# A change to a kernel

A Trainium2 kernel in Tile. Each change is traced through the code before it is run; then its result is given, and at the end why.

## The inputs

The reference program's inputs, by name, type and shape:

~~~text
x: float32 [4, 1024, 512]
ctx_1024: float32 [4, 1024, 512]
L0_xattn_Wq: float32 [512, 512]
L0_xattn_Wk: float32 [512, 512]
L0_xattn_Wv: float32 [512, 512]
L0_xattn_bv: float32 [512]
L0_xattn_Wo: float32 [512, 512]
L0_xattn_bo: float32 [512]
L0_ffn_controller: float32 [512, 32, 4]
L0_ffn_f1: float32 [512, 32, 4, 32]
L0_ffn_bias: float32 [32, 4, 32]
L0_ffn_f2: float32 [32, 4, 32, 512]
~~~

## The kernel

This version passes the check below.

~~~python
import math
from collections import deque
from contextlib import ExitStack
import concourse.bass as bass
import concourse.tile as tile
from concourse import mybir
from concourse.bass import ds, ts
from concourse.masks import make_identity
from concourse._compat import with_exitstack
F32 = mybir.dt.float32
BF16 = mybir.dt.bfloat16
AF = mybir.ActivationFunctionType
ALU = mybir.AluOpType
AX = mybir.AxisListType
PSUM = bass.MemoryType.PSUM
P = 128
EPS = 1e-5
NEG = -3.0e38
def layernorm_stats(nc, pool, x, n, eps_exp):
    stats = pool.tile([P, n, 6], F32, tag="ln_stats", name="ln_stats")
    mv = pool.tile([P, n, 2], F32, tag="ln_mv", name="ln_mv")
    rstd = pool.tile([P, n], F32, tag="ln_rstd", name="ln_rstd")
    for i in range(n):
        nc.vector.bn_stats(stats[:, i, :], x[:, i, :])
        nc.vector.bn_aggr(mv[:, i, :], stats[:, i, :])
    nc.vector.tensor_scalar_add(rstd, mv[:, :, 1], EPS)
    nc.gpsimd.tensor_tensor(rstd, rstd, eps_exp[:, :n], ALU.pow)
    return mv, rstd
@with_exitstack
def attention_phase(ctx: ExitStack, tc, consts, x, ctxT, wqT, wkT, wvT, bv, woT, bo, x2_dram):
    nc = tc.nc
    ident, ident16, mhalf = consts
    B, D, S = ctxT.shape
    HD = 32
    NC = D // P
    NT = S // P
    R = P // HD
    HS = 512
    scale = 1.0 / math.sqrt(HD)
    NU = B * NC
    wpool = ctx.enter_context(tc.tile_pool(name="attn_w", bufs=1))
    cpool = ctx.enter_context(tc.tile_pool(name="attn_ctx", bufs=3))
    kvpool = ctx.enter_context(tc.tile_pool(name="attn_kv", bufs=3))
    qpool = ctx.enter_context(tc.tile_pool(name="attn_q", bufs=2))
    ppool = ctx.enter_context(tc.tile_pool(name="attn_p", bufs=7))
    apool = ctx.enter_context(tc.tile_pool(name="attn_acc", bufs=3))
    spool = ctx.enter_context(tc.tile_pool(name="attn_small", bufs=2))
    opool = ctx.enter_context(tc.tile_pool(name="attn_out", bufs=2))
    ps_s = ctx.enter_context(tc.tile_pool(name="ps_s", bufs=3, space=PSUM))
    ps_av = ctx.enter_context(tc.tile_pool(name="ps_av", bufs=1, space=PSUM))
    ps_m = ctx.enter_context(tc.tile_pool(name="ps_m", bufs=1, space=PSUM))
    weights = {}
    def load_weight(key, src):
        w = wpool.tile([P, NC, D], F32, tag=f"w_{key}", name=f"w_{key}")
        nc.sync.dma_start(w, src.rearrange("(c p) n -> p c n", p=P))
        weights[key] = w
    cts, xnTs = {}, {}
    def load_ctx(b, half):
        ct = cpool.tile([P, NC, HS], F32, tag="ct", name=f"ct_{b}_{half}")
        nc.sync.dma_start(ct, ctxT[b, :, ts(half, HS)].rearrange("(c p) t -> p c t", p=P))
        cts[b, half] = ct
    x_t = x.rearrange("b (h t p) d -> b h p t d", p=P, t=4)
    def ln_steps(b):
        held = {}
        def begin(half):
            if half == 0:
                xnTs[b] = qpool.tile([P, NC, S], F32, tag="xnT", name=f"xnT_{b}", bufs=1)
            xt = qpool.tile([P, 4, D], F32, tag="xt", name=f"xt_{b}_{half}", bufs=1)
            nc.sync.dma_start(xt, x_t[b, half])
            held[half] = (xt, *layernorm_stats(nc, spool, xt, 4, mhalf))
        def step(t):
            half, i = divmod(t, 4)
            if i == 0:
                begin(half)
            xt, mv, rstd = held[half]
            xn = qpool.tile([P, D], F32, tag="xn", name=f"xn_{b}_{t}")
            nc.vector.tensor_scalar(
                xn, xt[:, i, :], mv[:, i, 0:1], rstd[:, i : i + 1], ALU.subtract, ALU.mult
            )
            px = ps_m.tile([P, NC, P], F32, tag="pm", name=f"px_{b}_{t}")
            for c in range(NC):
                nc.tensor.transpose(px[:, c, :], xn[:, ts(c, P)], ident)
            nc.scalar.copy(xnTs[b][:, :, ts(t, P)], px)
        return [lambda t=t: step(t) for t in range(NT)]
    ks, vs, qs = {}, {}, {}
    def kq_steps(u):
        b, hc = divmod(u, NC)
        def k_step(half):
            if half == 0:
                ks[u] = kvpool.tile([P, S], F32, tag="kT", name=f"kT_{u}")
            pk = ps_m.tile([P, HS], F32, tag="pm", name=f"pk_{u}_{half}")
            for c in range(NC):
                nc.tensor.matmul(
                    pk, lhsT=weights["k"][:, c, ts(hc, P)], rhs=cts[b, half][:, c, :],
                    start=(c == 0), stop=(c == NC - 1),
                )
                yield
            nc.scalar.copy(ks[u][:, ts(half, HS)], pk)
        def q_step(half):
            if half == 0:
                qs[u] = kvpool.tile([P, S], F32, tag="qT", name=f"qT_{u}")
            pq = ps_m.tile([P, HS], F32, tag="pm", name=f"pq_{u}_{half}")
            for c in range(NC):
                nc.tensor.matmul(
                    pq, lhsT=weights["q"][:, c, ts(hc, P)], rhs=xnTs[b][:, c, ts(half, HS)],
                    start=(c == 0), stop=(c == NC - 1),
                )
                yield
            nc.scalar.activation(qs[u][:, ts(half, HS)], pq, AF.Copy, scale=scale)
        return [q_step(0), k_step(0), q_step(1), k_step(1)]
    def v_steps(u):
        b, hc = divmod(u, NC)
        def v_step(half):
            if half == 0:
                vs[u] = kvpool.tile([P, NT, P], F32, tag="v", name=f"v_{u}", bufs=2)
            pv = ps_m.tile([P, 4, P], F32, tag="pm", name=f"pv_{u}_{half}")
            for t in range(4):
                for c in range(NC):
                    nc.tensor.matmul(
                        pv[:, t, :], lhsT=cts[b, half][:, c, ts(t, P)],
                        rhs=weights["v"][:, c, ts(hc, P)],
                        start=(c == 0), stop=(c == NC - 1),
                    )
                yield
            nc.vector.tensor_tensor(
                vs[u][:, ts(half, 4), :], pv,
                bv_sb[:, ts(hc, P)].unsqueeze(1).to_broadcast([P, 4, P]), ALU.add,
            )
        return [v_step(0), v_step(1)]
    atTs = {}
    def o_steps(b):
        def o_step(t):
            xt = opool.tile([P, D], F32, tag="xr", name=f"xr_{b}_{t}")
            nc.sync.dma_start(xt, x[b, ts(t, P), :])
            nc.gpsimd.tensor_tensor(xt, xt, bo_sb, ALU.add)
            po = ps_m.tile([P, D], F32, tag="pm", name=f"po_{b}_{t}")
            for c in range(NC):
                nc.tensor.matmul(
                    po, lhsT=atTs[b * NC + c][:, ts(t, P)], rhs=weights["o"][:, c, :],
                    start=(c == 0), stop=(c == NC - 1),
                )
                yield
            x2 = opool.tile([P, D], F32, tag="x2", name=f"x2_{b}_{t}")
            nc.vector.tensor_tensor(x2, po, xt, ALU.add)
            nc.gpsimd.dma_start(x2_dram[ds(b * S + t * P, P), :], x2)
        return [o_step(t) for t in range(NT)]
    masks = []
    for name, base in (("first", 0), ("strict", -1)):
        m = wpool.tile([P, P], BF16, tag=f"mask_{name}", name=f"mask_{name}")
        nc.gpsimd.memset(m, 0.0)
        nc.gpsimd.affine_select(
            out=m, in_=m, compare_op=ALU.is_ge, fill=NEG, base=base,
            pattern=[[-(P + 2), P]], channel_multiplier=P + 1,
        )
        masks.append(m)
    ones16 = wpool.tile([P, P], BF16, tag="ones16", name="ones16")
    nc.gpsimd.memset(ones16, 1.0)
    pick = wpool.tile([P, 4, HD], F32, tag="pick", name="pick")
    spread = wpool.tile([P, 4, P], F32, tag="spread", name="spread")
    nc.gpsimd.memset(pick, 0.0)
    for g in range(4):
        for m in range(g, HD, 4):
            nc.gpsimd.memset(pick[:, g, m : m + 1], 1.0)
        nc.vector.tensor_copy(
            spread[:, g, :].rearrange("p (r m) -> p r m", m=HD),
            ident.rearrange("p (r m) -> p r m", m=HD)[:, :, g : g + 1].to_broadcast([P, R, HD]),
        )
    mxs_tiles = []
    for n in range(2):
        m = wpool.tile([P, 4, R, HD], BF16, tag=f"mxs{n}", name=f"mxs{n}")
        nc.vector.memset(m, 0.0)
        mxs_tiles.append(m)
    nms, mxTs = {}, {}
    pieces = [(i, c0, min(HS, (i + 1) * P - c0)) for i in range(NT) for c0 in range(0, (i + 1) * P, HS)]
    def score_piece(u, k):
        i, c0, n = pieces[k]
        kT, qT = ks[u], qs[u]
        half = i // 4
        if (u, half) not in nms:
            nms[u, half] = spool.tile([P, 2, 4, R], F32, tag=f"nm{half}", name=f"nm_{u}_{half}")
        nm = nms[u, half]
        scs = [
            ps_s.tile([P, 2, HS], F32, tag="sc", name=f"sc_{u}_{k}_{g}") for g in range(2)
        ]
        diag = c0 + n == (i + 1) * P
        for r in range(R):
            rr = ds(r * HD, HD)
            nc.tensor.matmul(
                scs[r // 2][:, r % 2, :n], lhsT=qT[rr, ts(i, P)], rhs=kT[rr, ds(c0, n)],
                start=True, stop=not diag,
            )
        if diag:
            for r in range(R):
                nc.tensor.matmul(
                    scs[r // 2][:, r % 2, ds(n - P, P)], lhsT=ident16,
                    rhs=masks[0 if i == 0 else 1], start=False, stop=True,
                )
        for g in range(2):
            nc.vector.tensor_reduce(
                nm[:, c0 // HS, i % 4, ts(g, 2)], scs[g][:, :, :n], AX.X, ALU.max, negate=True
            )
    def split_maxima(u, half):
        nm = nms.pop((u, half))
        if half == 1:
            nc.vector.tensor_tensor(nm[:, 0], nm[:, 0], nm[:, 1], ALU.min)
        mxs = mxs_tiles[half]
        n = nm[:, 0]
        nc.vector.tensor_copy(mxs[:, :, :, 0], n)
        rest = spool.tile([P, 4, R], F32, tag="rest", name=f"rest_{u}_{half}")
        nc.vector.tensor_tensor(rest, n, mxs[:, :, :, 0], ALU.subtract)
        nc.vector.tensor_copy(mxs[:, :, :, 1], rest)
        nc.vector.tensor_tensor(rest, rest, mxs[:, :, :, 1], ALU.subtract)
        nc.vector.tensor_copy(mxs[:, :, :, 2], rest)
        pt = ps_m.tile([P, 4, P], BF16, tag="pm", name=f"pmx_{u}_{half}")
        for i in range(4):
            nc.tensor.transpose(pt[:, i, :], mxs[:, i].rearrange("p r m -> p (r m)"), ident16)
        mxT = spool.tile([P, HS], BF16, tag=f"mxT{half}", name=f"mxT_{u}_{half}")
        nc.vector.tensor_copy(mxT, pt.rearrange("p i q -> p (i q)"))
        mxTs[u, half] = mxT
    blocks = [(h, j) for h in range(2) for j in range(4 * (h + 1))]
    prs, accs, avs = {}, {}, {}
    def first_query(h, j):
        return max(0, j - 4 * h) * P
    def key_block(u, k):
        h, j = blocks[k]
        kT, qT, mxT = ks[u], qs[u], mxTs[u, h]
        q0 = first_query(h, j)
        n = HS - q0
        scs = [
            ps_s.tile([P, 2, HS], F32, tag="sc", name=f"st_{u}_{k}_{g}") for g in range(2)
        ]
        for r in range(R):
            rr = ds(r * HD, HD)
            nc.tensor.matmul(
                scs[r // 2][:, r % 2, :n], lhsT=kT[rr, ts(j, P)],
                rhs=qT[rr, ds(h * HS + q0, n)], start=True, stop=False,
            )
        for r in range(R):
            rr = ds(r * HD, HD)
            nc.tensor.matmul(
                scs[r // 2][:, r % 2, :n], lhsT=ones16[rr, :], rhs=mxT[rr, ds(q0, n)],
                start=False, stop=True,
            )
        prs[u, k] = []
        for g in range(2):
            pr = ppool.tile([P, 2, HS], F32, tag="pr", name=f"pr_{u}_{k}_{g}")
            nc.scalar.activation(pr[:, :, :n], scs[g][:, :, :n], AF.Exp)
            if j >= 4 * h:
                d = pr[:, :, :P]
                nc.gpsimd.affine_select(
                    out=d, in_=d, compare_op=ALU.is_ge, fill=0.0, base=0 if j == 0 else -1,
                    pattern=[[0, 2], [P + 1, P]], channel_multiplier=-(P + 2),
                )
            prs[u, k].append(pr)
        for g, engine in ((0, nc.vector), (1, nc.gpsimd)):
            pr = prs[u, k][g]
            if j == 1:
                acc = apool.tile([P, 2, HS], F32, tag="acc", name=f"acc_{u}_{h}_{g}")
                accs[u, h, g] = acc
                before = prs[u, k - 1][g]
                if q0:
                    engine.tensor_copy(acc[:, :, :q0], before[:, :, :q0])
                engine.tensor_tensor(acc[:, :, q0:], before[:, :, q0:], pr[:, :, :n], ALU.add)
            elif j > 1:
                acc = accs[u, h, g][:, :, q0:]
                engine.tensor_tensor(acc, acc, pr[:, :, :n], ALU.add)
    def weigh_values(u, k):
        h, j = blocks[k]
        q0 = first_query(h, j)
        last = 4 * (h + 1) - 1
        if j == 0:
            avs[u, h] = ps_av.tile([P, HS], F32, tag="av", name=f"av_{u}_{h}")
        pr = prs[u, k]
        for r in range(R):
            rr = ds(r * HD, HD)
            nc.tensor.matmul(
                avs[u, h][rr, q0:], lhsT=vs[u][:, j, rr], rhs=pr[r // 2][:, r % 2, : HS - q0],
                start=(j == 0), stop=(j == last),
            )
        if j == last:
            raw = opool.tile([P, HS], F32, tag="raw", name=f"raw_{u}_{h}")
            nc.scalar.copy(raw, avs.pop((u, h)))
            avs[u, h] = raw
        if k:
            prs.pop((u, k - 1), None)
    def normalize(u, h):
        pd = ps_m.tile([P, P], F32, tag="pm", name=f"pd_{u}_{h}")
        for g in range(4):
            for r in range(R):
                nc.tensor.matmul(
                    pd[ds(r * HD, HD), :], lhsT=pick[:, g, :],
                    rhs=accs[u, h, r // 2][:, r % 2, ts(g, P)],
                    start=(g == 0), stop=(g == 3),
                )
        rd = spool.tile([P, P], F32, tag="rd", name=f"rd_{u}_{h}")
        nc.vector.reciprocal(rd, pd)
        yield True
        pb = ps_m.tile([P, 4, P], F32, tag="pm", name=f"pb_{u}_{h}")
        for g in range(4):
            nc.tensor.matmul(pb[:, g, :], lhsT=spread[:, g, :], rhs=rd, start=True, stop=True)
        if h == 0:
            atTs[u] = opool.tile([P, S], F32, tag="atT", name=f"atT_{u}", bufs=5)
        nc.vector.tensor_tensor(
            atTs[u][:, ts(h, HS)], avs.pop((u, h)), pb.rearrange("p g q -> p (g q)"), ALU.mult
        )
    fill, due = deque(), deque()
    def run(steps):
        for step in steps:
            if callable(step):
                step()
            else:
                for _ in step:
                    pass
    def some(count):
        if due and next(due[0], None) is None:
            due.popleft()
        while count > 0 and fill:
            step = fill[0]
            if callable(step):
                fill.popleft()()
                count -= 1
            else:
                try:
                    next(step)
                    count -= 1
                except StopIteration:
                    fill.popleft()
    load_weight("q", wqT)
    ln0 = ln_steps(0)
    run(ln0[:1])
    load_ctx(0, 0)
    load_weight("k", wkT)
    load_ctx(0, 1)
    load_weight("v", wvT)
    bv_sb = wpool.tile([P, D], F32, tag="bv", name="bv_sb")
    nc.sync.dma_start(bv_sb, bv.partition_broadcast(P))
    bo_sb = wpool.tile([P, D], F32, tag="bo", name="bo_sb")
    nc.sync.dma_start(bo_sb, bo.partition_broadcast(P))
    load_weight("o", woT)
    run(ln0[1:])
    run(kq_steps(0))
    STEPS = len(blocks)
    LAG = 2
    pending = deque()
    for u in range(-1, NU):
        b, hc = divmod(u, NC)
        todo = []
        if u >= 0:
            if hc == 0 and b > 0:
                todo += o_steps(b - 1)
        if u + 1 < NU:
            todo += v_steps(u + 1)
        if u + 2 < NU:
            todo += kq_steps(u + 2)
        if hc == 1 and b + 1 < B and u >= 0:
            todo += ln_steps(b + 1)
            load_ctx(b + 1, 0)
        if hc == 2 and b + 1 < B and u >= 0:
            load_ctx(b + 1, 1)
        fill.extend(todo)
        weight = sum(1 if callable(t) else 4 for t in todo)
        given = 0
        for k in range(STEPS):
            if u + 1 < NU:
                score_piece(u + 1, k)
                if k == 4:
                    split_maxima(u + 1, 0)
            share = weight * (k + 1) // STEPS - given
            some(share)
            given += share
            if u >= 0:
                if k == 1 and (u, 1) not in mxTs:
                    split_maxima(u, 1)
                key_block(u, k)
            if len(pending) > LAG - 1:
                pending.popleft()()
            if u >= 0:
                def after(u=u, k=k):
                    weigh_values(u, k)
                    h, j = blocks[k]
                    if j == 4 * (h + 1) - 1:
                        due.append(normalize(u, h))
                pending.append(after)
        run(fill)
        fill.clear()
    while pending:
        pending.popleft()()
    while due:
        some(0)
    run(o_steps(B - 1))
@with_exitstack
def ffn_phase(ctx: ExitStack, tc, consts, x2_dram, ctrl, f1, biasT, f2, tie, out, y_dram):
    nc = tc.nc
    ident, _, mhalf = consts
    N, D = x2_dram.shape
    ES, F, T = 128, 32, 32
    G = N // T
    NT = N // P
    NC = D // P
    NQ = ES // 4
    GH = G // 2
    keep = ctx.enter_context(tc.tile_pool(name="ffn_keep", bufs=1))
    permT = keep.tile([ES, N], F32, tag="permT", name="permT")
    inner = keep.tile([P, NQ, G], F32, tag="inner", name="inner")
    bias_sb = keep.tile([P, NQ], F32, tag="bias", name="bias_sb")
    nc.sync.dma_start(bias_sb, biasT)
    with ExitStack() as first:
        rows = first.enter_context(tc.tile_pool(name="ffn_rows", bufs=1))
        xn = rows.tile([P, NT, D], F32, tag="xn2", name="xn2")
        perm = rows.tile([P, NT, ES], F32, tag="perm", name="perm")
        with ExitStack() as routing:
            rpool = routing.enter_context(tc.tile_pool(name="ffn_route", bufs=2))
            rw = routing.enter_context(tc.tile_pool(name="ffn_route_w", bufs=1))
            ps_x = routing.enter_context(tc.tile_pool(name="ps_x", bufs=3, space=PSUM))
            ps_l = routing.enter_context(tc.tile_pool(name="ps_l", bufs=2, space=PSUM))
            ctrl_sb = rw.tile([P, NC, ES], F32, tag="ctrl", name="ctrl_sb")
            nc.sync.dma_start(ctrl_sb, ctrl.rearrange("(c p) e -> p c e", p=P))
            tie_sb = rw.tile([P, T], F32, tag="tie", name="tie_sb")
            nc.sync.dma_start(tie_sb, tie)
            NB = 4
            for q in range(NT // NB):
                xt = rpool.tile([P, NB, D], F32, tag="xt", name=f"xt2_{q}")
                nc.sync.dma_start(
                    xt, x2_dram[ts(q, NB * P), :].rearrange("(t p) d -> p t d", p=P)
                )
                mv, rstd = layernorm_stats(nc, rpool, xt, NB, mhalf)
                xnT = rpool.tile([P, NC, NB * P], F32, tag="xnT", name=f"xnT2_{q}")
                for i in range(NB):
                    t = q * NB + i
                    nc.vector.tensor_scalar(
                        xn[:, t, :], xt[:, i, :], mv[:, i, 0:1], rstd[:, i : i + 1],
                        ALU.subtract, ALU.mult,
                    )
                    px = ps_x.tile([P, NC, P], F32, tag="px", name=f"px2_{t}")
                    for c in range(NC):
                        nc.tensor.transpose(px[:, c, :], xn[:, t, ts(c, P)], ident)
                    nc.scalar.copy(xnT[:, :, ts(i, P)], px)
                pl = ps_l.tile([ES, NB * P], F32, tag="pl", name=f"pl_{q}")
                for c in range(NC):
                    nc.tensor.matmul(
                        pl, lhsT=ctrl_sb[:, c, :], rhs=xnT[:, c, :],
                        start=(c == 0), stop=(c == NC - 1),
                    )
                ng = NB * P // T
                lg = rpool.tile([ES, ng, T], F32, tag="lg", name=f"lg_{q}")
                nc.vector.tensor_tensor(
                    lg, pl.rearrange("e (g t) -> e g t", t=T),
                    tie_sb.unsqueeze(1).to_broadcast([ES, ng, T]), ALU.add,
                )
                mx = rpool.tile([ES, ng], F32, tag="mx", name=f"mx_{q}")
                nc.vector.tensor_reduce(mx, lg, AX.X, ALU.max)
                nc.vector.tensor_tensor(
                    permT[:, ts(q, NB * P)].rearrange("e (g t) -> e g t", t=T), lg,
                    mx.unsqueeze(2).to_broadcast([ES, ng, T]), ALU.is_equal,
                )
                pp = ps_x.tile([P, NB, ES], F32, tag="px", name=f"pp_{q}")
                for i in range(NB):
                    nc.tensor.transpose(pp[:, i, :], permT[:, ts(q * NB + i, P)], ident)
                nc.scalar.copy(perm[:, ts(q, NB), :], pp)
        dpool = first.enter_context(tc.tile_pool(name="ffn_disp", bufs=2))
        f1pool = first.enter_context(tc.tile_pool(name="ffn_f1", bufs=4))
        ps_d = first.enter_context(tc.tile_pool(name="ps_d", bufs=4, space=PSUM))
        ps_i = first.enter_context(tc.tile_pool(name="ps_i", bufs=4, space=PSUM))
        TH = NT // 2
        QB = NQ // 4
        for half in range(2):
            pis = [
                ps_i.tile([P, QB, GH], F32, tag="pi", name=f"pi_{half}_{k}") for k in range(4)
            ]
            for c in range(NC):
                f1s = []
                for k in range(4):
                    f1k = f1pool.tile([P, QB * P], F32, tag="f1", name=f"f1_{half}_{c}_{k}")
                    nc.sync.dma_start(f1k, f1[ts(c, P), ts(k, QB * P)])
                    f1s.append(f1k)
                disp = dpool.tile([P, ES, GH], F32, tag="disp", name=f"disp_{half}_{c}")
                disp_v = disp.rearrange("p e (t r) -> p r t e", r=4)
                for tb in range(TH // 4):
                    pds = [
                        ps_d.tile([P, 4, ES], F32, tag="pd", name=f"pd_{half}_{c}_{tb}_{r}")
                        for r in range(4)
                    ]
                    for i in range(4):
                        t = half * TH + tb * 4 + i
                        for r in range(4):
                            nc.tensor.matmul(
                                pds[r][:, i, :],
                                lhsT=xn[ts(r, T), t, ts(c, P)],
                                rhs=perm[ts(r, T), t, :],
                                start=True, stop=True,
                            )
                    for r in range(4):
                        dst = disp_v[:, r, ts(tb, 4), :]
                        if r % 2 == 0:
                            nc.vector.tensor_copy(dst, pds[r])
                        else:
                            nc.scalar.copy(dst, pds[r])
                for k in range(4):
                    for q in range(QB):
                        for j in range(4):
                            es = (k * QB + q) * 4 + j
                            nc.tensor.matmul(
                                pis[k][ts(j, F), q, :],
                                lhsT=f1s[k][:, ds((q * 4 + j) * F, F)],
                                rhs=disp[:, es, :],
                                start=(c == 0 and q == 0), stop=(c == NC - 1),
                                skip_group_check=True,
                            )
            for k in range(4):
                for q in range(QB):
                    nq = k * QB + q
                    nc.scalar.activation(
                        inner[:, nq, ts(half, GH)], pis[k][:, q, :], AF.Relu,
                        bias=bias_sb[:, nq : nq + 1],
                    )
    with ExitStack() as second:
        f2pool = second.enter_context(tc.tile_pool(name="ffn_f2", bufs=2))
        ypool = second.enter_context(tc.tile_pool(name="ffn_y", bufs=3))
        gpool = second.enter_context(tc.tile_pool(name="ffn_g", bufs=4))
        xpool = second.enter_context(tc.tile_pool(name="ffn_x", bufs=3))
        ps_y = second.enter_context(tc.tile_pool(name="ps_y", bufs=6, space=PSUM))
        ps_o = second.enter_context(tc.tile_pool(name="ps_o", bufs=2, space=PSUM))
        for qb in range(NQ // 8):
            f2b = f2pool.tile([P, 8, D], F32, tag="f2", name=f"f2_{qb}")
            nc.sync.dma_start(f2b, f2[ts(qb, 8 * P), :].rearrange("(q p) d -> p q d", p=P))
            for qi in range(8):
                q = qb * 8 + qi
                y = ypool.tile([G, 4, D], F32, tag="y", name=f"y_{q}")
                for j in range(4):
                    py = ps_y.tile([G, D], F32, tag="py", name=f"py_{q}_{j}")
                    nc.tensor.matmul(
                        py, lhsT=inner[ts(j, F), q, :], rhs=f2b[ts(j, F), qi, :],
                        start=True, stop=True,
                    )
                    if j % 2 == 0:
                        nc.vector.tensor_copy(y[:, j, :], py)
                    else:
                        nc.scalar.copy(y[:, j, :], py)
                nc.gpsimd.dma_start(y_dram[:, ts(q, 4), :], y)
        for t in range(NT):
            yg = gpool.tile([ES, 4, D], F32, tag="yg", name=f"yg_{t}")
            nc.sync.dma_start(yg, y_dram[ts(t, 4), :, :].rearrange("g e d -> e g d"))
            xt = xpool.tile([P, D], F32, tag="xr", name=f"xr_{t}")
            nc.sync.dma_start(xt, x2_dram[ts(t, P), :])
            po = ps_o.tile([P, D], F32, tag="po", name=f"po2_{t}")
            for r in range(4):
                nc.tensor.matmul(
                    po[ts(r, T), :], lhsT=permT[:, ds(t * P + r * T, T)], rhs=yg[:, r, :],
                    start=True, stop=True,
                )
            ot = xpool.tile([P, D], F32, tag="ot", name=f"ot_{t}")
            nc.vector.tensor_tensor(ot, po, xt, ALU.add)
            nc.gpsimd.dma_start(out[ts(t, P), :], ot)
@with_exitstack
def xattn_ffn(ctx: ExitStack, tc, x, ctxT, wqT, wkT, wvT, bv, woT, bo, ctrl, f1, biasT, f2, tie, out):
    nc = tc.nc
    B, S, D = x.shape
    N = B * S
    cpool = ctx.enter_context(tc.tile_pool(name="consts", bufs=1))
    dram = ctx.enter_context(tc.tile_pool(name="scratch", bufs=1, space=bass.MemoryType.DRAM))
    ident = cpool.tile([P, P], F32, tag="ident", name="ident")
    make_identity(nc, ident)
    ident16 = cpool.tile([P, P], BF16, tag="ident16", name="ident16")
    nc.vector.tensor_copy(ident16, ident)
    mhalf = cpool.tile([P, 4], F32, tag="mhalf", name="mhalf")
    nc.gpsimd.memset(mhalf, -0.5)
    consts = (ident, ident16, mhalf)
    x2_dram = dram.tile([N, D], F32, tag="x2d", name="x2_dram")
    y_dram = dram.tile([N // 32, 128, D], F32, tag="yd", name="y_dram")
    attention_phase(tc, consts, x, ctxT, wqT, wkT, wvT, bv, woT, bo, x2_dram)
    ffn_phase(tc, consts, x2_dram, ctrl, f1, biasT, f2, tie, out, y_dram)
def kernel(**inputs):
    import numpy as np
    import concourse.bacc as bacc
    from concourse.bass_utils import run_bass_kernel_spmd
    a = {k.replace("L0_", ""): np.asarray(v) for k, v in inputs.items()}
    B, S, D = a["x"].shape
    tie = np.arange(32, dtype=np.float32) * (np.float32(1e-6) / np.float32(31))
    arrays = {
        "x": a["x"],
        "ctxT": a["ctx_1024"].transpose(0, 2, 1),
        "wqT": a["xattn_Wq"].T,
        "wkT": a["xattn_Wk"].T,
        "wvT": a["xattn_Wv"].T,
        "bv": a["xattn_bv"],
        "woT": a["xattn_Wo"].T,
        "bo": a["xattn_bo"],
        "ctrl": a["ffn_controller"].reshape(D, 128),
        "f1": a["ffn_f1"].reshape(D, 4096),
        "biasT": a["ffn_bias"].reshape(32, 128).T,
        "f2": a["ffn_f2"].reshape(4096, D),
        "tie": np.broadcast_to(tie, (128, 32)),
    }
    arrays = {f"in_{k}_dram": np.ascontiguousarray(v) for k, v in arrays.items()}
    nc = bacc.Bacc("TRN2", target_bir_lowering=False, num_devices=1)
    args = [
        nc.dram_tensor(k, v.shape, mybir.dt.from_np(v.dtype), kind="ExternalInput").ap()
        for k, v in arrays.items()
    ]
    out = nc.dram_tensor("out_dram", (B * S, D), F32, kind="ExternalOutput").ap()
    with tile.TileContext(nc) as tc:
        xattn_ffn(tc, *args, out)
    r = run_bass_kernel_spmd(nc, [arrays], core_ids=[0])
    return r.results[0]["out_dram"].reshape(B, S, D)
~~~

## The check

Each version is built for the chip and then run in the instruction-level simulator with its race detector on. The run must end, and the outputs must be finite and agree with the reference within bounds. A version can fail by a data race, a semaphore race, a deadlock, NaN or inf, wrong values, a read of memory that it has not written, or a refusal by the build. The simulator fills memory that was never written with NaN and refuses most reads of bytes that still belong to an earlier tile. Tile gives a tile its slot at its first write; tiles of one tag take their slots in the order in which the code first writes them, while other ready work may be reordered; a deadlock over slots is found when the kernel is built. The race detector takes semaphore waits and drains, with what follows from them, as order. Queue order serves between TensorE's matmuls and transposes, except in the row-tile case below; on another engine it does not order a compute instruction's write after an earlier compute instruction's read, whatever the distance. It also counts as data races, when nothing orders them, two engines on one PSUM bank and 32-partition quadrant, reads included; two matmuls from different row tiles of one tiling mode into one bank and quadrant; and two Pool instructions in which different Q7 cores both read or both write the same 16 partitions, the cores being counted from each operand's start partition. A wait on an engine's compute instruction covers its earlier compute instructions. Most reads of SBUF or PSUM bytes last written under another tensor's name are refused, padding included.

## Change 1, to the kernel above

~~~diff
--- before.py
+++ after.py
@@ -38,12 +38,17 @@
     HS = 512
     scale = 1.0 / math.sqrt(HD)
     NU = B * NC
+    LARGE, SMALL, TURN = 0.86, 0.11, 0.09
+    now, dve, act, bank = [0.0], [0.0], [0.0], [0.0]
+    def given(engine, cost):
+        engine[0] = max(engine[0], now[0] + 0.2) + cost
+        return engine[0]
     wpool = ctx.enter_context(tc.tile_pool(name="attn_w", bufs=1))
     cpool = ctx.enter_context(tc.tile_pool(name="attn_ctx", bufs=3))
     kvpool = ctx.enter_context(tc.tile_pool(name="attn_kv", bufs=3))
     qpool = ctx.enter_context(tc.tile_pool(name="attn_q", bufs=2))
-    ppool = ctx.enter_context(tc.tile_pool(name="attn_p", bufs=7))
-    apool = ctx.enter_context(tc.tile_pool(name="attn_acc", bufs=3))
+    ppool = ctx.enter_context(tc.tile_pool(name="attn_p", bufs=6))
+    apool = ctx.enter_context(tc.tile_pool(name="attn_acc", bufs=4))
     spool = ctx.enter_context(tc.tile_pool(name="attn_small", bufs=2))
     opool = ctx.enter_context(tc.tile_pool(name="attn_out", bufs=2))
     ps_s = ctx.enter_context(tc.tile_pool(name="ps_s", bufs=3, space=PSUM))
@@ -59,29 +64,39 @@
         ct = cpool.tile([P, NC, HS], F32, tag="ct", name=f"ct_{b}_{half}")
         nc.sync.dma_start(ct, ctxT[b, :, ts(half, HS)].rearrange("(c p) t -> p c t", p=P))
         cts[b, half] = ct
+    def load_step(b, half):
+        load_ctx(b, half)
+        return
+        yield
     x_t = x.rearrange("b (h t p) d -> b h p t d", p=P, t=4)
     def ln_steps(b):
-        held = {}
-        def begin(half):
+        held, ready = {}, {}
+        def load(half):
             if half == 0:
                 xnTs[b] = qpool.tile([P, NC, S], F32, tag="xnT", name=f"xnT_{b}", bufs=1)
             xt = qpool.tile([P, 4, D], F32, tag="xt", name=f"xt_{b}_{half}", bufs=1)
             nc.sync.dma_start(xt, x_t[b, half])
-            held[half] = (xt, *layernorm_stats(nc, spool, xt, 4, mhalf))
-        def step(t):
+            held[half] = xt
+        def center(t):
             half, i = divmod(t, 4)
             if i == 0:
-                begin(half)
+                held[half] = (held[half], *layernorm_stats(nc, spool, held[half], 4, mhalf))
             xt, mv, rstd = held[half]
             xn = qpool.tile([P, D], F32, tag="xn", name=f"xn_{b}_{t}")
             nc.vector.tensor_scalar(
                 xn, xt[:, i, :], mv[:, i, 0:1], rstd[:, i : i + 1], ALU.subtract, ALU.mult
             )
+            ready[t] = xn
+        def step(t):
+            if t % 4 < 3:
+                center(t + 1)
+            xn = ready.pop(t)
             px = ps_m.tile([P, NC, P], F32, tag="pm", name=f"px_{b}_{t}")
             for c in range(NC):
                 nc.tensor.transpose(px[:, c, :], xn[:, ts(c, P)], ident)
+            yield 4 * SMALL, act, 0.6
             nc.scalar.copy(xnTs[b][:, :, ts(t, P)], px)
-        return [lambda t=t: step(t) for t in range(NT)]
+        return load, center, step
     ks, vs, qs = {}, {}, {}
     def kq_steps(u):
         b, hc = divmod(u, NC)
@@ -94,7 +109,7 @@
                     pk, lhsT=weights["k"][:, c, ts(hc, P)], rhs=cts[b, half][:, c, :],
                     start=(c == 0), stop=(c == NC - 1),
                 )
-                yield
+                yield (LARGE,) if c < NC - 1 else (LARGE, act, 0.6)
             nc.scalar.copy(ks[u][:, ts(half, HS)], pk)
         def q_step(half):
             if half == 0:
@@ -105,9 +120,9 @@
                     pq, lhsT=weights["q"][:, c, ts(hc, P)], rhs=xnTs[b][:, c, ts(half, HS)],
                     start=(c == 0), stop=(c == NC - 1),
                 )
-                yield
+                yield (LARGE,) if c < NC - 1 else (LARGE, act, 0.6)
             nc.scalar.activation(qs[u][:, ts(half, HS)], pq, AF.Copy, scale=scale)
-        return [q_step(0), k_step(0), q_step(1), k_step(1)]
+        return [q_step(0), q_step(1)], [k_step(0), k_step(1)]
     def v_steps(u):
         b, hc = divmod(u, NC)
         def v_step(half):
@@ -121,29 +136,34 @@
                         rhs=weights["v"][:, c, ts(hc, P)],
                         start=(c == 0), stop=(c == NC - 1),
                     )
-                yield
+                yield (LARGE,) if t < 3 else (LARGE, dve, 0.7)
             nc.vector.tensor_tensor(
                 vs[u][:, ts(half, 4), :], pv,
                 bv_sb[:, ts(hc, P)].unsqueeze(1).to_broadcast([P, 4, P]), ALU.add,
             )
         return [v_step(0), v_step(1)]
     atTs = {}
-    def o_steps(b):
-        def o_step(t):
-            xt = opool.tile([P, D], F32, tag="xr", name=f"xr_{b}_{t}")
-            nc.sync.dma_start(xt, x[b, ts(t, P), :])
-            nc.gpsimd.tensor_tensor(xt, xt, bo_sb, ALU.add)
-            po = ps_m.tile([P, D], F32, tag="pm", name=f"po_{b}_{t}")
-            for c in range(NC):
-                nc.tensor.matmul(
-                    po, lhsT=atTs[b * NC + c][:, ts(t, P)], rhs=weights["o"][:, c, :],
-                    start=(c == 0), stop=(c == NC - 1),
-                )
-                yield
-            x2 = opool.tile([P, D], F32, tag="x2", name=f"x2_{b}_{t}")
-            nc.vector.tensor_tensor(x2, po, xt, ALU.add)
-            nc.gpsimd.dma_start(x2_dram[ds(b * S + t * P, P), :], x2)
-        return [o_step(t) for t in range(NT)]
+    residuals = {}
+    def load_residual(b, t):
+        xt = opool.tile([P, D], F32, tag="xr", name=f"xr_{b}_{t}", bufs=3)
+        nc.sync.dma_start(xt, x[b, ts(t, P), :])
+        nc.gpsimd.tensor_tensor(xt, xt, bo_sb, ALU.add)
+        residuals[b, t] = xt
+    def o_step(b, t, pool=ps_m, tag="pm", ahead=None):
+        if (b, t) not in residuals:
+            load_residual(b, t)
+        if ahead:
+            load_residual(*ahead)
+        po = pool.tile([P, D], F32, tag=tag, name=f"po_{b}_{t}")
+        for c in range(NC):
+            nc.tensor.matmul(
+                po, lhsT=atTs[b * NC + c][:, ts(t, P)], rhs=weights["o"][:, c, :],
+                start=(c == 0), stop=(c == NC - 1),
+            )
+            yield (LARGE,) if c < NC - 1 else (LARGE, dve, 0.7)
+        xt = residuals.pop((b, t))
+        nc.vector.tensor_tensor(xt, po, xt, ALU.add)
+        nc.gpsimd.dma_start(x2_dram[ds(b * S + t * P, P), :], xt)
     masks = []
     for name, base in (("first", 0), ("strict", -1)):
         m = wpool.tile([P, P], BF16, tag=f"mask_{name}", name=f"mask_{name}")
@@ -195,6 +215,8 @@
                     scs[r // 2][:, r % 2, ds(n - P, P)], lhsT=ident16,
                     rhs=masks[0 if i == 0 else 1], start=False, stop=True,
                 )
+        now[0] += LARGE * n / HS + TURN + (0.3 if diag else 0.0)
+        given(dve, 2 * (0.15 + 2.1e-3 * n))
         for g in range(2):
             nc.vector.tensor_reduce(
                 nm[:, c0 // HS, i % 4, ts(g, 2)], scs[g][:, :, :n], AX.X, ALU.max, negate=True
@@ -211,10 +233,13 @@
         nc.vector.tensor_copy(mxs[:, :, :, 1], rest)
         nc.vector.tensor_tensor(rest, rest, mxs[:, :, :, 1], ALU.subtract)
         nc.vector.tensor_copy(mxs[:, :, :, 2], rest)
+        given(dve, 1.0)
+        yield None
         pt = ps_m.tile([P, 4, P], BF16, tag="pm", name=f"pmx_{u}_{half}")
         for i in range(4):
             nc.tensor.transpose(pt[:, i, :], mxs[:, i].rearrange("p r m -> p (r m)"), ident16)
-        mxT = spool.tile([P, HS], BF16, tag=f"mxT{half}", name=f"mxT_{u}_{half}")
+        yield 0.3, dve, 0.4
+        mxT = spool.tile([P, HS], BF16, tag=f"mxT{half}", name=f"mxT_{u}_{half}", bufs=1 + half)
         nc.vector.tensor_copy(mxT, pt.rearrange("p i q -> p (i q)"))
         mxTs[u, half] = mxT
     blocks = [(h, j) for h in range(2) for j in range(4 * (h + 1))]
@@ -241,6 +266,8 @@
                 scs[r // 2][:, r % 2, :n], lhsT=ones16[rr, :], rhs=mxT[rr, ds(q0, n)],
                 start=False, stop=True,
             )
+        now[0] += (LARGE * 1.25) * n / HS + TURN
+        given(act, 2 * (0.2 + 1.8e-3 * n))
         prs[u, k] = []
         for g in range(2):
             pr = ppool.tile([P, 2, HS], F32, tag="pr", name=f"pr_{u}_{k}_{g}")
@@ -252,18 +279,23 @@
                     pattern=[[0, 2], [P + 1, P]], channel_multiplier=-(P + 2),
                 )
             prs[u, k].append(pr)
-        for g, engine in ((0, nc.vector), (1, nc.gpsimd)):
-            pr = prs[u, k][g]
-            if j == 1:
-                acc = apool.tile([P, 2, HS], F32, tag="acc", name=f"acc_{u}_{h}_{g}")
-                accs[u, h, g] = acc
-                before = prs[u, k - 1][g]
-                if q0:
-                    engine.tensor_copy(acc[:, :, :q0], before[:, :, :q0])
-                engine.tensor_tensor(acc[:, :, q0:], before[:, :, q0:], pr[:, :, :n], ALU.add)
-            elif j > 1:
-                acc = accs[u, h, g][:, :, q0:]
-                engine.tensor_tensor(acc, acc, pr[:, :, :n], ALU.add)
+    def add_sums(u, k, g, engine):
+        h, j = blocks[k]
+        q0 = first_query(h, j)
+        n = HS - q0
+        pr = prs[u, k][g]
+        if j == 1:
+            acc = apool.tile([P, 2, HS], F32, tag="acc", name=f"acc_{u}_{h}_{g}")
+            accs[u, h, g] = acc
+            before = prs[u, k - 1][g]
+            if q0:
+                engine.tensor_copy(acc[:, :, :q0], before[:, :, :q0])
+            engine.tensor_tensor(acc[:, :, q0:], before[:, :, q0:], pr[:, :, :n], ALU.add)
+        elif j > 1:
+            acc = accs[u, h, g][:, :, q0:]
+            engine.tensor_tensor(acc, acc, pr[:, :, :n], ALU.add)
+        if engine is nc.vector and j:
+            given(dve, 0.1 + 2.2e-3 * n)
     def weigh_values(u, k):
         h, j = blocks[k]
         q0 = first_query(h, j)
@@ -277,8 +309,10 @@
                 avs[u, h][rr, q0:], lhsT=vs[u][:, j, rr], rhs=pr[r // 2][:, r % 2, : HS - q0],
                 start=(j == 0), stop=(j == last),
             )
+        now[0] += LARGE * (HS - q0) / HS + TURN
         if j == last:
-            raw = opool.tile([P, HS], F32, tag="raw", name=f"raw_{u}_{h}")
+            given(act, 0.6)
+            raw = opool.tile([P, HS], F32, tag="raw", name=f"raw_{u}_{h}", bufs=1)
             nc.scalar.copy(raw, avs.pop((u, h)))
             avs[u, h] = raw
         if k:
@@ -292,44 +326,74 @@
                     rhs=accs[u, h, r // 2][:, r % 2, ts(g, P)],
                     start=(g == 0), stop=(g == 3),
                 )
+        yield 0.9, dve, 1.0
         rd = spool.tile([P, P], F32, tag="rd", name=f"rd_{u}_{h}")
         nc.vector.reciprocal(rd, pd)
-        yield True
+        yield None
         pb = ps_m.tile([P, 4, P], F32, tag="pm", name=f"pb_{u}_{h}")
         for g in range(4):
             nc.tensor.matmul(pb[:, g, :], lhsT=spread[:, g, :], rhs=rd, start=True, stop=True)
+        yield 4 * 2 * SMALL, dve, 0.7
         if h == 0:
-            atTs[u] = opool.tile([P, S], F32, tag="atT", name=f"atT_{u}", bufs=5)
+            atTs[u] = opool.tile([P, S], F32, tag="atT", name=f"atT_{u}", bufs=7)
         nc.vector.tensor_tensor(
             atTs[u][:, ts(h, HS)], avs.pop((u, h)), pb.rearrange("p g q -> p (g q)"), ALU.mult
         )
-    fill, due = deque(), deque()
-    def run(steps):
-        for step in steps:
-            if callable(step):
-                step()
-            else:
-                for _ in step:
-                    pass
-    def some(count):
-        if due and next(due[0], None) is None:
-            due.popleft()
-        while count > 0 and fill:
-            step = fill[0]
-            if callable(step):
-                fill.popleft()()
-                count -= 1
-            else:
-                try:
-                    next(step)
-                    count -= 1
-                except StopIteration:
-                    fill.popleft()
+    fill, soon = deque(), deque()
+    open_step, owed = [None], [0.0]
+    def run(step):
+        for part in step:
+            if part:
+                now[0] += part[0]
+    def advance(step):
+        part = next(step, None)
+        if part is None:
+            return False
+        now[0] += part[0]
+        owed[0] -= part[0]
+        if len(part) == 1:
+            return True
+        bank[0] = given(part[1], part[2])
+        more = next(step, "end")
+        if more is None:
+            soon.append((now[0] + 1.5, step))
+        return False
+    def choose(force):
+        for i in range(len(soon)):
+            if soon[i][0] <= now[0] or (force and not fill):
+                step = soon[i][1]
+                del soon[i]
+                return step
+        return fill.popleft() if fill else None
+    def slot(credit):
+        owed[0] += credit
+        while owed[0] > 0:
+            if open_step[0] is None:
+                if now[0] < bank[0]:
+                    return
+                open_step[0] = choose(False)
+                if open_step[0] is None:
+                    return
+            if not advance(open_step[0]):
+                open_step[0] = None
+    def one_part():
+        if open_step[0] is None:
+            open_step[0] = choose(True)
+        if not advance(open_step[0]):
+            open_step[0] = None
+    def begin(step, wait):
+        next(step)
+        soon.append((now[0] + wait, step))
     load_weight("q", wqT)
-    ln0 = ln_steps(0)
-    run(ln0[:1])
+    ln_load, ln_center, ln_step = ln_steps(0)
+    ln_load(0)
+    ln_center(0)
     load_ctx(0, 0)
     load_weight("k", wkT)
+    for t in range(4):
+        run(ln_step(t))
+    ln_load(1)
+    ln_center(4)
     load_ctx(0, 1)
     load_weight("v", wvT)
     bv_sb = wpool.tile([P, D], F32, tag="bv", name="bv_sb")
@@ -337,57 +401,84 @@
     bo_sb = wpool.tile([P, D], F32, tag="bo", name="bo_sb")
     nc.sync.dma_start(bo_sb, bo.partition_broadcast(P))
     load_weight("o", woT)
-    run(ln0[1:])
-    run(kq_steps(0))
+    for t in range(4, NT):
+        run(ln_step(t))
+    for steps in kq_steps(0):
+        for step in steps:
+            run(step)
+    def o_todo(b, t0, t1):
+        return [o_step(b, t, ahead=(b, t + 1) if t + 1 < NT else None) for t in range(t0, t1)]
     STEPS = len(blocks)
     LAG = 2
-    pending = deque()
+    pending, sums = deque(), deque()
+    next_ln = None
     for u in range(-1, NU):
         b, hc = divmod(u, NC)
-        todo = []
-        if u >= 0:
-            if hc == 0 and b > 0:
-                todo += o_steps(b - 1)
-        if u + 1 < NU:
-            todo += v_steps(u + 1)
-        if u + 2 < NU:
-            todo += kq_steps(u + 2)
-        if hc == 1 and b + 1 < B and u >= 0:
-            todo += ln_steps(b + 1)
+        q_todo, k_todo = kq_steps(u + 2) if u + 2 < NU else ([], [])
+        v_todo = v_steps(u + 1) if u + 1 < NU else []
+        more = 0 <= b < B - 1
+        rows = []
+        if b > 0:
+            if hc == 0:
+                load_residual(b - 1, 0)
+            ends = (4, 6, 8, 8) if more else (2, 3, 5, 8)
+            rows = o_todo(b - 1, ends[hc - 1] if hc else 0, ends[hc])
+        norm = []
+        if more and hc == 1:
+            next_ln = ln_steps(b + 1)
+            next_ln[0](0)
+            next_ln[1](0)
+            norm = [next_ln[2](t) for t in range(4)]
             load_ctx(b + 1, 0)
-        if hc == 2 and b + 1 < B and u >= 0:
-            load_ctx(b + 1, 1)
-        fill.extend(todo)
-        weight = sum(1 if callable(t) else 4 for t in todo)
-        given = 0
+        elif more and hc == 2:
+            next_ln[0](1)
+            next_ln[1](4)
+            norm = [next_ln[2](t) for t in range(4, NT)]
+        if more and hc == 2:
+            fill.extend(v_todo + [load_step(b + 1, 1)] + norm + q_todo + k_todo + rows)
+        else:
+            fill.extend(q_todo + v_todo + k_todo + norm + rows)
+        total = 4 * LARGE * (len(fill) - len(norm)) + 4 * SMALL * len(norm) + 4.0
+        owed[0] = 0.0
         for k in range(STEPS):
             if u + 1 < NU:
                 score_piece(u + 1, k)
                 if k == 4:
-                    split_maxima(u + 1, 0)
-            share = weight * (k + 1) // STEPS - given
-            some(share)
-            given += share
+                    begin(split_maxima(u + 1, 0), 3.0)
+                if k == STEPS - 1:
+                    begin(split_maxima(u + 1, 1), 3.0)
+            slot(total / (2 * STEPS))
             if u >= 0:
-                if k == 1 and (u, 1) not in mxTs:
-                    split_maxima(u, 1)
+                h, j = blocks[k]
+                while (u, h) not in mxTs:
+                    one_part()
                 key_block(u, k)
-            if len(pending) > LAG - 1:
+            if sums:
+                sums.popleft()()
+            if len(pending) == LAG or (pending and u < 0):
                 pending.popleft()()
             if u >= 0:
-                def after(u=u, k=k):
+                def add(u=u, k=k):
+                    add_sums(u, k, 0, nc.vector)
+                def weigh(u=u, k=k):
                     weigh_values(u, k)
                     h, j = blocks[k]
                     if j == 4 * (h + 1) - 1:
-                        due.append(normalize(u, h))
-                pending.append(after)
-        run(fill)
-        fill.clear()
+                        soon.append((now[0], normalize(u, h)))
+                add_sums(u, k, 1, nc.gpsimd)
+                sums.append(add)
+                pending.append(weigh)
+            slot(total / (2 * STEPS))
+        while fill or open_step[0]:
+            one_part()
+    while sums:
+        sums.popleft()()
     while pending:
         pending.popleft()()
-    while due:
-        some(0)
-    run(o_steps(B - 1))
+    while soon or open_step[0]:
+        one_part()
+    for t in range(NT):
+        run(o_step(B - 1, t, ps_s, "sc", (B - 1, t + 1) if t + 1 < NT else None))
 @with_exitstack
 def ffn_phase(ctx: ExitStack, tc, consts, x2_dram, ctrl, f1, biasT, f2, tie, out, y_dram):
     nc = tc.nc
@@ -567,7 +658,8 @@
     consts = (ident, ident16, mhalf)
     x2_dram = dram.tile([N, D], F32, tag="x2d", name="x2_dram")
     y_dram = dram.tile([N // 32, 128, D], F32, tag="yd", name="y_dram")
-    attention_phase(tc, consts, x, ctxT, wqT, wkT, wvT, bv, woT, bo, x2_dram)
+    with tc.manual_schedule(engines={mybir.EngineType.PE}):
+        attention_phase(tc, consts, x, ctxT, wqT, wkT, wvT, bv, woT, bo, x2_dram)
     ffn_phase(tc, consts, x2_dram, ctrl, f1, biasT, f2, tie, out, y_dram)
 def kernel(**inputs):
     import numpy as np
~~~

### Trace

1. The hunks, in order.
   - A cost model is added in plain Python: `now`, `dve`, `act`, `bank`, `given`.
   - `ppool` goes from 7 to 6 buffers and `apool` from 3 to 4.
   - `load_step` wraps `load_ctx`. `ln_steps` splits into load, center and step.
   - The k, q and v steps yield costs. `o_steps` becomes `load_residual` (tag "xr", 3 buffers) and `o_step`, which writes its sum into `xt`.
   - `split_maxima` becomes a generator, and tag "mxT1" has 2 buffers.
   - `add_sums` leaves `key_block`. `raw` drops to 1 buffer. `normalize` yields twice more, and `atT` goes from 5 to 7.
   - `choose`, `advance`, `slot`, `one_part` and `begin` replace `some`. The unit loop is rewritten, with `ends` spreading the output rows.
   - TensorE gets `manual_schedule`, so its order is the code's order.

2. Sizes. `po` [P, D] in one bank and the 512-column matmuls fit D = 512, so NC = 4. `S` = 1024 gives NT = 8 and STEPS = 4 + 8 = 12. The FFN bound G ≤ 128 gives B ≤ 4. The inputs give B = 4, so NU = 16; test the dependence on B later.

3. Python paths. Does each generator end where `advance` expects? `split_maxima` stops at `yield None` in `begin`. Its second part yields `0.3, dve, 0.4`, and the next call ends it with "end". `normalize` yields a 3-tuple, then None, and goes to `soon`; its second part ends likewise. The old local `given` is removed, so the function is not shadowed. This closes.

4. `pr` with 6 buffers. Block k takes the two slots of block k-3. `weigh(k-3)` is emitted at step k-1. `add_sums(k-3, g=0)` is emitted at step k-2. For j == 1 the `before` tile of k-1 is read by the g=0 add at step k+1, before block k+2 reuses it. This closes in TensorE order.

5. `ct` and `xnT`. The load of `(b+1, 1)` reuses the slot of `(b, 0)`, whose last readers are the v steps at hc = 2. `fill.extend(v_todo + [load_step(b + 1, 1)] + ...)` puts those first. At hc = 1 `q_todo` precedes `norm`, so the old `xnT` is read before the single slot is rewritten. Both close.

6. `v` with 2 buffers. v of u+1 reuses v of u-1, last read by `weigh(u-1, 11)`, emitted at k = 1. At hc = 2 v comes first. For b = 0, hc = 2 the credit is 29.84/24 = 1.24 per slot, so its add is emitted in the first slot of k = 1, and `if now[0] < bank[0]: return` stops another "pm" step there. The weigh follows, then the next "pm" user. With rows (1.53 per slot) the add falls in the second slot of k = 0. Then `now` grows by 0.82 at score piece 1, while the bank is at least 0.9 ahead. It closes narrowly.

7. `acc` and `raw`. `acc` of (u, 1) needs `normalize(u-1, 1)`, pushed at k = 1 and due at once. `raw` of (u, 0) needs that generator's second part before `weigh(u, 4)` at k = 6. At u = 15 the credit is (4·0.86·3 + 4)/24 = 0.597 per slot. Row 5 takes slots up to k = 2, split_maxima follows, then normalize part one at k = 3 and part two at the second slot of k = 4. This is before k = 6.

8. `atT` with 7 buffers. Which tiles live at once? In a middle batch (b < B-1) `ends = (4, 6, 8, 8)`: the rows of batch b-1 finish at hc = 2, and `while fill or open_step[0]` drains them. At hc = 3 the eighth tile finds the previous batch's four released. In the last batch `more` is False, so `ends = (2, 3, 5, 8)`, and rows 5, 6 and 7 of batch 2 are put into the fill of u = 15. Each row reads `atTs[b * NC + c]` for all four c, so tiles 8 to 11 live until row 7's matmuls. Tiles 12 to 14 are needed by the final rows. That is seven tiles, all seven slots, when `atT_15` is first written.

9. When is that first write, against row 7? `normalize(15, 0)` is appended by `weigh(15, 3)`, emitted at k = 5, with time `now[0]`. Continuing step 7, owed is about 0.45 after the second slot of k = 4. The first slot of k = 5 returns on the bank. Then key block 5 (1.165) and the weigh (0.305) advance `now`. The second slot of k = 5 has 1.64: `choose` looks at `soon` first and runs part one (0.9). At k = 6 key block 6 and weigh 4 add about 2.1, more than the 1.5 delay, so the second slot runs part two: `pb`, its four matmuls and the multiply into `atTs[15]`. Rows 6 and 7 are still in `fill`.

10. Could the rows precede after all? Rows 5 to 7 cost 10.3, plus 0.3 and 1.78 for the other steps: about 12.4. Credit through the second slot of k = 6 is 14 · 0.597 = 8.4. `one_part` runs early only while mxT is missing, which cannot supply the difference. `choose` prefers any due entry over `fill`, so a modest timing shift does not put row 7 first.

11. The cycle. The multiply reads `pb` and writes `atT_15`, so it needs an `atT` slot. The slot needs row 7's matmuls. Rows 6 and 7 write `po` with `tag="pm"` in `ps_m`, `bufs=1`, first written after `pb`, so they need `pb` released. `pb` is released only after that multiply. One tag's first writes keep code order, and TensorE's order is fixed by `manual_schedule`, so reordering on VectorE cannot break it. With B = 2 the same holds at u = 7 (tiles 0 to 6 held); only B = 1 would avoid it.

12. Remaining places. The final `o_step` calls use tag "sc" with a [P, D] tile, within the two-bank slot. "xr" with three buffers covers one row ahead. In-place `xt` before the DMA is a tracked dependency. No other fault appears.

13. Weighing. The slot cycle over `atT` and "pm" in the last unit does not depend on run timing and is met when the kernel is built. The forecast is a deadlock.

Verdict before the run: it deadlocks (chance of passing: 7 in 100).

### Result

The version deadlocked.

~~~text
DeadlockException: Deadlock detected!
Tile xr_3_0_9369 (needed by I-9370, InstDMACopy from kernel.py::149) is waiting for a slot of tag 'xr' of pool 'attn_out' (bufs=3); all of that tag's slots are held by xr_2_5_8903, xr_2_6_9218, xr_2_7_9250.
Tile atT_15_9196 (needed by I-9197, InstTensorTensor from kernel.py::339) is waiting for a slot of tag 'atT' of pool 'attn_out' (bufs=7); all of that tag's slots are held by atT_10_6631, atT_11_7164, atT_12_7720, atT_13_8257, atT_14_8835, atT_8_5389, atT_9_5996.
Tile po_2_5_9221 (needed by I-9222, InstMatmult from kernel.py::159) is waiting for a slot of tag 'pm' of pool 'ps_m' (bufs=1); all of that tag's slots are held by pb_15_0_9191.
If the tiles on a line above must be live at the same time, raise bufs= for their tag or give some of them another tag.
  line 693, in kernel: with tile.TileContext(nc) as tc:
~~~

## Trying a fix

Step 11 names this cycle: `atT_15` waits while `atT_8` to `atT_14` hold all seven slots, and `po_2_5` waits for `pb_15_0`. The message adds that even row 5 comes after `pb_15_0`. Batch 2's remaining rows must be issued before `normalize(15, 0)` is queued.

~~~diff
--- before.py
+++ after.py
@@ -465,4 +465,8 @@
                     h, j = blocks[k]
                     if j == 4 * (h + 1) - 1:
+                        if u == NU - 1 and h == 0:
+                            while fill or open_step[0]:
+                                one_part()
+                            owed[0] = 0.0
                         soon.append((now[0], normalize(u, h)))
                 add_sums(u, k, 1, nc.gpsimd)
~~~

Rows 5 to 7 now take "pm" before `pb_15_0`, so their matmuls release `atT_8` to `atT_11` in time. An eighth buffer would need 4 KiB more, above the roughly 208 KiB available; this patch adds no space. Clearing `owed` keeps the forced work from delaying `normalize(15, 0)`. The drain precedes `weigh(15, 4)`, so the raw and acc order of the unit stays. The remaining risk is a later fault or race that the deadlock hid. Chance of passing: 84 in 100.

The patched version passed the check.

The run confirms that issuing the remaining rows before `normalize(15, 0)` is queued cures the deadlock and leaves no other fault for the check; the patched version was not run on a chip. It gives up spreading those rows over the last unit's slots: they come in one run at k = 5. Middle batches need no mending, since their rows end at `hc == 2`. Clearing `owed` was not tested alone, so its need is not proven.

## Why change 1 failed

The check's text gives one half of the rule: first writes of one tag keep code order. The other half is that Tile passes a slot on only after the last use of its tile. Before the change, `o_steps(b - 1)` entered the fill at `hc == 0` and `run(fill)` emptied it within that unit. Four tiles of the old batch and one new tile then fitted `bufs=5`, and no row was left for a later unit.

On a chip. The build stops while the instructions are being ordered, so no program exists and nothing reaches a chip.

The trace in hindsight. Steps 8 and 11 decided it and hold on the count of tiles and on the cycle.

Step 7 is false at "Row 5 takes slots up to k = 2": the message shows that row 5 begins only after `pb`, and `xr_2_6`, loaded as that row begins, is numbered after it. In step 9 "Rows 6 and 7 are still in `fill`" and in step 11 "Rows 6 and 7 write `po`" both leave out row 5. The "owed is about 0.45" of step 9 rests on the same false order, so the slots that steps 7 and 9 give for the parts of `normalize` are not established.

The message's `xr_3_0` and `atT_15` fit the inputs' B = 4, which step 2 took. The patched version passed, so the slots of "v", which step 6 found to close narrowly, cause no deadlock at this size; the pass does not confirm that step's figures.

To carry over. When deferred work is spread over later units, count the tiles that its unfinished pieces keep live against `bufs`. Then check whether the instruction that makes the next first write of that tag must run before another tile gives up a slot, in PSUM or SBUF, which those pieces need.
